# A change to a kernel

A Trainium2 kernel in raw Bass. Each change is traced through the code before it is run; then its result is given, and at the end why.

## The inputs

From the reference program:

~~~python
kernel_name = 'mk_macaron_d1_jaxref_r8_b293f8'
~~~

The reference program's inputs, by name, type and shape:

~~~text
L0_attn_x: float32 [2, 2048, 128]
L0_attn_rope_cos: float32 [508, 4]
L0_attn_rope_sin: float32 [508, 4]
L0_attn_wq: float32 [128, 128]
L0_attn_wk: float32 [128, 128]
L0_attn_wv: float32 [128, 128]
L0_attn_wo: float32 [128, 128]
L0_attn_q_norm_w: float32 [8]
L0_attn_k_norm_w: float32 [8]
L0_ffn_gate_w: float32 [8, 128]
L0_ffn_w_gate: float32 [8, 128, 176]
L0_ffn_w_up: float32 [8, 128, 176]
L0_ffn_w_down: float32 [8, 176, 128]
L0_ffn_sw_gate: float32 [128, 176]
L0_ffn_sw_up: float32 [128, 176]
L0_ffn_sw_down: float32 [176, 128]
L0_ffn_shared_gate_w: float32 [1, 128]
~~~

## The kernel

This version passes the check below. Parts that the changes do not touch are left out, as marked.

~~~python
from contextlib import ExitStack
import concourse.bass as bass
from concourse import mybir
F32 = mybir.dt.float32
F32R = mybir.dt.float32r
BF16 = mybir.dt.bfloat16
ALU = mybir.AluOpType
ACT = mybir.ActivationFunctionType
AX = mybir.AxisListType
P = 128
D = 128
BATCH, SEQ = 2, 2048
T = BATCH * SEQ
NT = T // P
BLK = 512
NB = T // BLK
TPB = BLK // P
BPS = SEQ // BLK
E = 8
I = 176
R = (E + 1) * I
CH = -(-R // P)
TAIL = R - (CH - 1) * P
TAIL_UP = P // 2
assert 0 < TAIL <= TAIL_UP and E * I <= (CH - 1) * P
HEADS, HD = 16, 8
HD1 = HD + 1
BH = BATCH * HEADS
PATCH = 508
KT = SEQ // P
LN_EPS, RMS_EPS = 1e-5, 1e-6
BUFS = 3
PROBS = 4
W_DMAS = (3, 2, 3)
PRIME = 1
PAIRS = [(0, 0), (0, 1), (0, 2), (1, 0), (1, 1), (2, 0)]
KR = len(PAIRS) * HD
MR = 3
# ... lines 39 to 41 left out
def flat(a):
    return a[:] if len(a.shape) == 2 else a[:].rearrange("p c d -> p (c d)")
def prime(eng, *sems):
    for s in sems:
        eng.sem_inc(s, PRIME)
def build(nc, x_in, rope_cos, rope_sin, wq, wk, wv, wo, q_norm_w, k_norm_w, gate_w, w_gate, w_up,
          w_down, sw_gate, sw_up, sw_down, shared_gate_w, c_ident, c_expert_rows, c_block_rows,
          c_dim_rows, c_pair_rows, c_head_mean, c_swap, c_rank, out):
    x_dram = x_in.rearrange("b (n p) d -> p (b n) d", p=P)
# ... lines 51 to 58 stand in the diff
            return ctx.enter_context(nc.sbuf_tensor(name, shape, dt))
        def sem(name):
            return ctx.enter_context(nc.semaphore(name))
        ps = ctx.enter_context(nc.psum_tensor("ps", [P, 8, BLK], F32))
        x = sb("x", [P, NT, D])
        stats = sb("stats", [P, NT, 6])
        xnT = [sb("xnT" + part, [P, T], F32R) for part in ("_hi", "_lo")]
        wgate = [sb("wgate" + part, [P, CH * P], F32R) for part in ("_hi", "_lo")]
        wup = [sb("wup" + part, [P, CH * P], F32R) for part in ("_hi", "_lo")]
        wdown = [sb("wdown" + part, [P, CH, D], F32R) for part in ("_hi", "_lo")]
        ident = sb("ident", [P, P])
        identb = sb("identb", [P, P], BF16)
        expert_rows = sb("expert_rows", [3 * (E + 1), CH * P], BF16)
        block_rows = sb("block_rows", [P, NB, P])
        head_mean = sb("head_mean", [P, HEADS])
# ... lines 74 to 79 left out
        woT = sb("woT", [P, D])
        norm_w = sb("norm_w", [P, 2])
        rope = sb("rope", [P, 2, BLK])
        logits = sb("logits", [P, NT, E + 1])
        combT = sb("combT", [3 * (E + 1), T], BF16)
        v = sb("v", [P, BATCH, HEADS, KT, HD])
        q_head = [sb(f"q_head{i}", [P, SEQ], BF16) for i in range(BUFS)]
        k_head = [sb(f"k_head{i}", [P, SEQ], BF16) for i in range(BUFS)]
        vals = [sb(f"vals{i}", [P, KT, 32]) for i in range(BUFS)]
        with ExitStack() as weights_ctx:
            raw_w = [weights_ctx.enter_context(nc.sbuf_tensor("raw_" + w, [P, CH * P], F32))
                     for w in ("wgate", "wup", "wdown")]
            w_loaded = [sem("ld_" + w) for w in ("wgate", "wup", "wdown")]
            loaded = sem("ld_loaded")
            load_phase(nc, sem, sb, locals())
            norm_phase(nc, sem, "n1", ps, x, stats, xnT, ident, gateT, logits,
                       weights=list(zip(raw_w, (wgate, wup, wdown), w_loaded, W_DMAS)),
                       late=(loaded, 16 * 4))
        routing_phase(nc, sem, "r1", ps, logits, rank, identb, combT)
        expert_phase(nc, sem, "e1", ps, x, xnT, wgate, wup, wdown, expert_rows, combT, ident,
                     stats=stats)
        norm_phase(nc, sem, "n2", ps, x, stats, xnT, ident)
        qk_loaded = [sem(f"qk_loaded{i}") for i in range(BUFS)]
# ... lines 103 to 111 stand in the diff
                     out_dram=out_dram)
def load_phase(nc, sem, sb, g):
    ps, ident, raw_w = g["ps"], g["ident"], g["raw_w"]
    x_loaded = [sem(f"ld_x_loaded{i}") for i in range(4)]
    consts = sem("ld_consts")
    filled = sem("ld_filled")
    turned = sem("ld_turned")
    copied = sem("ld_copied")
    lows = sem("ld_lows")
    with ExitStack() as tmp:
        def tb(name, shape, dt=F32):
            return tmp.enter_context(nc.sbuf_tensor(name, shape, dt))
        raw = tb("ld_raw", [P, 4, D])
        raw_gate = tb("ld_gate", [E + 1, D])
        raw_rope = tb("ld_rope", [P, 2, TPB, HD // 2])
        ropeT = tb("ld_ropeT", [HD // 2, 2, BLK])
        rows32 = tb("ld_rows32", [3 * (E + 1), CH * P])
        dim_rows = tb("ld_dim_rows", [HD, P])
        pair_rows = tb("ld_pair_rows", [HD // 2, 2, P])
        raw_nw = tb("ld_nw", [HD, 2])
        first_turned = P - (PATCH - (TPB - 1) * P)
        block = tmp.enter_context(nc.Block())
        @block.sync
        def _(sp):
# ... lines 136 to 151 left out
            w_loaded, loaded = g["w_loaded"], g["loaded"]
# ... lines 153 to 159 left out
            assert full * P == E * I and (CH - full - 1) * P < I <= (CH - full) * P
# ... lines 161 to 165 left out
            sp.dma_start(g["block_rows"][:], g["c_block_rows"]).then_inc(loaded, 16)
            sp.dma_start(g["head_mean"][:], g["c_head_mean"]).then_inc(loaded, 16)
            sp.dma_start(g["swap"][:], g["c_swap"]).then_inc(loaded, 16)
            sp.dma_start(g["rank"][:], g["c_rank"]).then_inc(loaded, 16)
            sp.wait_ge(consts, 16 * 16)
        @block.gpsimd
        def _(pool):
            for i in range(BUFS):
                pool.memset(g["q_head"][i][:], 0.0)
                pool.memset(g["k_head"][i][:], 1.0)
        @block.scalar
        def _(act):
            n = NT // 4
            for i in range(4):
                act.dma_start(g["x"][:, i * n:(i + 1) * n, :],
                              g["x_dram"][:, i * n:(i + 1) * n, :]).then_inc(x_loaded[i], 16)
        @block.tensor
        def _(pe):
            pe.wait_ge(consts, 16 * 16)
            for i in range(4):
                pe.transpose(ps[:, i, 0:D], raw[:, i, :], ident[:]).then_inc(turned, 1)
            pe.transpose(ps[:, 4, 0:E + 1], raw_gate[:], ident[0:E + 1, 0:E + 1]).then_inc(turned, 1)
            pe.matmul(ps[:, 5, 0:2], dim_rows[:], raw_nw[:], start=True, stop=True).then_inc(turned, 1)
            for i in range(2):
                for n in range(TPB):
                    last = pe.transpose(ps[0:HD // 2, 6 + i, n * P:(n + 1) * P], raw_rope[:, i, n, :], ident[:])
                last.then_inc(turned, 1)
            pe.wait_ge(lows, 4)
            for i in range(2):
                pe.wait_ge(copied, 7 + i)
                pe.matmul(ps[:, i, :], pair_rows[:, i, :], ropeT[:, i, :], start=True, stop=True).then_inc(turned, 1)
        @block.vector
        def _(dve):
# ... lines 199 to 206 left out
            for i in range(BUFS):
                dve.memset(g["vals"][i][:, :, HD:HD1], 1.0)
                dve.memset(g["vals"][i][:, :, HD1:32], 0.0)
            for n in range(NT):
                if n % (NT // 4) == 0:
                    dve.wait_ge(x_loaded[n // (NT // 4)], 16)
                dve.bn_stats(g["stats"][:, n, :], g["x"][:, n, :])
# ... lines 214 to 216 left out
            for parts, made in small:
                dve.tensor_copy(parts[HI][:, 0:made.shape[-1]], made).then_inc(copied, 1)
            dve.tensor_copy(g["woT"][:], ps[:, 3, 0:D]).then_inc(copied, 1)
            dve.tensor_scalar(g["norm_w"][:, 0:1], ps[:, 5, 0:1], float(HD) ** -0.5, None, ALU.mult).then_inc(copied, 1)
            for i in range(2):
                dve.wait_ge(turned, 7 + i)
                dve.tensor_copy(ropeT[:, i, :], ps[0:HD // 2, 6 + i, :]).then_inc(copied, 1)
            dve.wait_ge(copied, 4)
            for parts, made in small:
                n = made.shape[-1]
                dve.tensor_tensor(parts[LO][:, 0:n], made, parts[HI][:, 0:n].bitcast(F32), ALU.subtract).then_inc(lows, 1)
            dve.tensor_copy(g["norm_w"][:, 1:2], ps[:, 5, 1:2])
            dve.tensor_copy(g["identb"][:], ident[:])
# ... lines 230 to 233 left out
def norm_phase(nc, sem, tag, ps, x, stats, xnT, ident, gateT=None, logits=None,
# ... lines 235 to 245 left out
    kept = sem(tag + "_kept")
    TURNED, SCORED, BACK, BANKS = 0, 3, 5, 3
    NE = E + 1
    with ExitStack() as tmp:
        def tb(name, shape):
            return tmp.enter_context(nc.sbuf_tensor(f"{tag}_{name}", shape, F32))
# ... lines 252 to 256 left out
        spread = tb("spread", [P, NT])
# ... lines 258 to 261 left out
        scoresT = tb("scoresT", [NE, 2, BLK])
        block = tmp.enter_context(nc.Block())
        @block.vector
        def _(dve):
            even, odd = stats[:, :, 0:3], stats[:, :, 3:6]
            dve.tensor_tensor(total[:], even[:, :, 1], odd[:, :, 1], ALU.add).then_inc(step, 1)
            dve.tensor_tensor(diff[:], even[:, :, 1], odd[:, :, 1], ALU.subtract).then_inc(step, 1)
            dve.tensor_tensor(within[:], even[:, :, 2], odd[:, :, 2], ALU.add).then_inc(step, 1)
            dve.wait_ge(step, 3)
            dve.scalar_tensor_tensor(between[:], diff[:], 0.25, diff[:], ALU.mult, ALU.mult).then_inc(step, 1)
            dve.tensor_scalar(spread[:], within[:], 1.0 / D, LN_EPS, ALU.mult, ALU.add).then_inc(step, 1)
            dve.tensor_scalar(mean[:], total[:], 0.5, None, ALU.mult).then_inc(step, 1)
            dve.wait_ge(step, 6)
            dve.tensor_tensor(var[:], between[:], spread[:], ALU.add).then_inc(step, 1)
            dve.wait_ge(rooted, 1)
            dve.reciprocal(rstd[:], std[:]).then_inc(step, 1)
            dve.wait_ge(step, 8)
            def low(b):
                dve.wait_ge(rounded, b + 1)
                cols = slice(b * BLK, (b + 1) * BLK)
                dve.tensor_tensor(xnT[LO][:, cols], ps[:, TURNED + b % BANKS, :], xnT[HI][:, cols].bitcast(F32),
                                  ALU.subtract).then_inc(rest, 1)
            for b in range(NB):
                if b >= 2:
                    dve.wait_ge(turned, b - 1)
                for j in range(TPB):
                    n = b * TPB + j
                    last = dve.tensor_scalar(xn[:, b % 2, j, :], x[:, n, :], mean[:, n:n + 1], rstd[:, n:n + 1],
                                             ALU.subtract, ALU.mult)
                last.then_inc(normed, 1)
                if b >= 1:
                    low(b - 1)
            low(NB - 1)
        @block.tensor
        def _(pe):
            def route(b):
                pe.wait_ge(rest, b + 1)
                if b >= 2:
                    pe.wait_ge(scored_kept, b - 1)
                for n, (wp, xp) in enumerate(PASSES):
                    last = pe.matmul(ps[:, SCORED + b % 2, :], gateT[wp][:], xnT[xp][:, b * BLK:(b + 1) * BLK],
                                     start=(n == 0), stop=(n == len(PASSES) - 1))
                last.then_inc(scored, 1)
            def turn_back(b):
                pe.wait_ge(scored_kept, b + 1)
                if b >= 2:
                    pe.wait_ge(kept, b - 1)
                for j in range(TPB):
                    last = pe.transpose(ps[:, BACK + b % 2, j * NE:(j + 1) * NE], scoresT[:, b % 2, j * P:(j + 1) * P],
                                        ident[0:NE, 0:NE])
                last.then_inc(back, 1)
            for b in range(NB + 4):
                if b < NB:
                    pe.wait_ge(normed, b + 1)
                    if b >= BANKS:
                        pe.wait_ge(rest, b - BANKS + 1)
                    for j in range(TPB):
                        last = pe.transpose(ps[:, TURNED + b % BANKS, j * P:(j + 1) * P], xn[:, b % 2, j, :], ident[:])
                    last.then_inc(turned, 1)
                if gateT is not None and 2 <= b < NB + 2:
                    route(b - 2)
                if gateT is not None and b >= 4:
                    turn_back(b - 4)
        @block.scalar
        def _(act):
            act.wait_ge(step, 7)
            act.activation(std[:], var[:], ACT.Sqrt).then_inc(rooted, 1)
            for b in range(NB + 4):
                if b < NB:
                    act.wait_ge(turned, b + 1)
                    act.activation(xnT[HI][:, b * BLK:(b + 1) * BLK], ps[:, TURNED + b % BANKS, :], ACT.Copy).then_inc(rounded, 1)
                if gateT is not None and 2 <= b < NB + 2:
                    n = b - 2
                    act.wait_ge(scored, n + 1)
                    if n >= 2:
                        act.wait_ge(back, n - 1)
                    act.activation(scoresT[:, n % 2, :], ps[0:NE, SCORED + n % 2, :], ACT.Copy).then_inc(scored_kept, 1)
                if 1 <= b < 1 + len(weights):
                    raw, parts, arrived, dmas = weights[b - 1]
                    act.wait_ge(arrived, 16 * dmas)
                    act.activation(flat(parts[HI]), raw[:], ACT.Copy).then_inc(w_rounded, 1)
                if gateT is not None and b >= 4:
                    n = b - 4
                    act.wait_ge(back, n + 1)
                    act.activation(logits[:, n * TPB:(n + 1) * TPB, :],
                                   ps[:, BACK + n % 2, 0:TPB * NE].rearrange("p (n e) -> p n e", e=NE),
                                   ACT.Copy).then_inc(kept, 1)
        @block.gpsimd
        def _(pool):
            for i, (raw, parts, _, _) in enumerate(weights):
                pool.wait_ge(w_rounded, i + 1)
                pool.tensor_tensor(flat(parts[LO]), raw[:], flat(parts[HI]).bitcast(F32), ALU.subtract)
        if late is not None:
            @block.sync
            def _(sp):
                sp.wait_ge(*late)
def routing_phase(nc, sem, tag, ps, logits, rank, identb, combT):
# ... lines 359 to 363 left out
    kept = sem(tag + "_kept")
    NE = E + 1
    with ExitStack() as tmp:
        def tb(name, shape, dt=F32):
            return tmp.enter_context(nc.sbuf_tensor(f"{tag}_{name}", shape, dt))
        ex = tb("ex", [P, NT, E])
        ex9 = tb("ex9", [P, NT, 1])
        prob = tb("prob", [P, NT, E])
# ... lines 372 to 379 left out
        block = tmp.enter_context(nc.Block())
# ... lines 381 to 383 left out
        def _(dve):
# ... lines 385 to 419 left out
        def _(act):
            act.activation(ex9[:], logits[:, :, E:NE], ACT.Exp, scale=-1.0).then_inc(exped, 1)
            act.wait_ge(shifted, 1)
            act.activation(ex[:], ex[:], ACT.Exp).then_inc(exped, 1)
            for b in range(NB):
                act.wait_ge(turned, b + 1)
                act.activation(combT[:, b * BLK:(b + 1) * BLK],
                               ps[0:3 * NE, b % 2, :].bitcast(BF16)[:, 0:BLK], ACT.Copy).then_inc(kept, 1)
        @block.tensor
        def _(pe):
            pe.wait_ge(split, 1)
            for b in range(NB):
                if b >= 2:
                    pe.wait_ge(kept, b - 1)
                for j in range(TPB):
                    last = pe.transpose(ps[0:3 * NE, b % 2, :].bitcast(BF16)[:, j * P:(j + 1) * P],
                                        parts[:, b * TPB + j, :, :].rearrange("p a e -> p (a e)"), identb[:])
                last.then_inc(turned, 1)
def expert_phase(nc, sem, tag, ps, x, xnT, wgate, wup, wdown, expert_rows, combT, ident, stats=None,
# ... lines 439 to 441 left out
    spread = sem(tag + "_spread")
# ... lines 443 to 452 left out
    rows = [P] * (CH - 1) + [TAIL]
# ... lines 454 to 457 left out
    with ExitStack() as tmp:
        def tb(name, shape, dt=F32):
            return tmp.enter_context(nc.sbuf_tensor(f"{tag}_{name}", shape, dt))
# ... lines 461 to 465 left out
        block = tmp.enter_context(nc.Block())
        GATE, UP, SPREAD, Y, YT = 0, 2, 4, 6, 7
# ... lines 468 to 475 left out
        def _(pe):
            def up(blk, par, c):
                n, i, cols = blk * CH + c, (par + c) % 2, slice(c * P, (c + 1) * P)
# ... lines 479 to 486 left out
                pe.matmul(ps[:, SPREAD + i, :], expert_rows[:, cols], combT[:, tokens],
                          start=True, stop=True).then_inc(spread, 1)
            def down(blk, par, c):
                pe.wait_ge(hidden_ready, blk * CH + c + 1)
                if c == 0:
                    pe.wait_ge(summed_kept, blk + PRIME)
# ... lines 493 to 502 left out
            def turn(blk, par, last):
# ... lines 504 to 512 left out
                pe.wait_ge(summed_kept, blk + 1 + PRIME)
                pe.wait_ge(added, blk + PRIME)
# ... lines 515 to 519 left out
        def _(act):
            def gate(blk, par, c):
                i = (par + c) % 2
                act.wait_ge(gated, blk * CH + c + 1)
                act.activation(silu[0:rows[c], i, :], ps[0:rows[c], GATE + i, :], ACT.Silu).then_inc(silued, 1)
            def round_hidden(blk, par, c):
                act.wait_ge(weighted, blk * CH + c + 1)
                act.activation(hidden[HI][0:rows[c], slot[par * CH + c], :], full[0:rows[c], (par + c) % 2, :],
                               ACT.Copy).then_inc(rounded, 1)
            def first():
                gate(0, 0, 0)
                gate(0, 0, 1)
                round_hidden(0, 0, 0)
            def turn(blk, par, last):
                for c in range(1, CH + 1):
                    if c + 1 < CH:
                        gate(blk, par, c + 1)
                    elif not last:
                        gate(blk + 1, 1 - par, c + 1 - CH)
                    if c < CH:
                        round_hidden(blk, par, c)
                    elif not last:
                        round_hidden(blk + 1, 1 - par, 0)
                act.wait_ge(summed, blk + 1)
                act.activation(yT[:], ps[:, Y, :], ACT.Copy).then_inc(summed_kept, 1)
            prime(act, summed_kept)
            over_blocks(act, first, turn)
        @block.vector
        def _(dve):
            def weigh(blk, par, c):
# ... lines 550 to 555 left out
                dve.tensor_tensor(prod[0:rows[c], i, :], silu[0:rows[c], i, :], up, ALU.mult).then_inc(product, 1)
                dve.wait_ge(product, n + 1)
                dve.wait_ge(spread, n + 1)
                if not (isinstance(n, int) and n < 2):
                    dve.wait_ge(hidden_ready, n - 1)
                dve.tensor_tensor(full[0:rows[c], i, :], prod[0:rows[c], i, :], ps[0:rows[c], SPREAD + i, :],
                                  ALU.mult).then_inc(weighted, 1)
# ... lines 563 to 565 left out
            def turn(blk, par, last):
# ... lines 567 to 573 left out
                dve.scalar_tensor_tensor(tiles, ps[:, YT, :], 0.5, tiles, ALU.mult, ALU.add).then_inc(added, 1)
                if stats is not None:
                    dve.wait_ge(added, blk + 1 + PRIME)
# ... lines 577 to 582 left out
        def _(pool):
            with pool.Fori(0, NB // 2) as it:
                for n2 in range(2 * CH):
                    pool.wait_ge(rounded, it * 2 * CH + n2 + 1)
                    r = rows[n2 % CH]
                    pool.tensor_tensor(hidden[LO][0:r, slot[n2], :], full[0:r, n2 % 2, :],
                                       hidden[HI][0:r, slot[n2], :].bitcast(F32), ALU.subtract).then_inc(hidden_ready, 1)
        if out_dram is not None:
            @block.sync
            def _(sp):
                with sp.Fori(0, NB) as blk:
                    sp.wait_ge(added, blk + 1 + PRIME)
                    sp.dma_start(out_dram[:, bass.ds(blk * TPB, TPB), :],
                                 x[:, bass.ds(blk * TPB, TPB), :]).then_inc(stored, 16)
                sp.wait_ge(stored, 16 * NB)
def qkv_phase(nc, sem, ps, xnT, weights, norm_w, head_mean, swap, rope, ident, v, q_rows, k_rows,
# ... lines 599 to 606 left out
    inverted = sem("qk_inverted")
    widened = sem("qk_widened")
    spread = sem("qk_spread")
# ... lines 610 to 620 left out
    ORDER = turned_blocks + [n for n in range(NB) if n not in turned_blocks]
    FIRST_DONE = max(ORDER.index(n) for n in range(BPS))
    assert len(turned_blocks) <= 2
# ... lines 624 to 626 left out
    FACTORS = 2 * TPB * HEADS
    with ExitStack() as tmp:
        def tb(name, shape, dt=F32):
            return tmp.enter_context(nc.sbuf_tensor("qk_" + name, shape, dt))
        eps = tb("eps", [P, 1])
        sq = tb("sq", [P, 2, 2, BLK])
        root = tb("root", [P, FACTORS])
        inv = tb("inv", [P, FACTORS])
        rstd = tb("rstd", [P, 2, 2, BLK])
        qn = tb("qn", [P, 2, 2, BLK])
        left = tb("left", [P, 2, 2, BLK])
        parts = tb("parts", [P, 2, 2, 3, BLK], BF16)
        block = tmp.enter_context(nc.Block())
        @block.tensor
        def _(pe):
            def project(m):
                cols = ORDER[m] * BLK
                for i in range(2):
                    if m >= 2:
                        pe.wait_ge(normed, 2 * (m - 2) + i + 1)
                    for n, (wp, xp) in enumerate(PASSES):
                        last = pe.matmul(ps[:, QK + 2 * (m % 2) + i, :], weights[i][wp][:], xnT[xp][:, cols:cols + BLK],
                                         start=(n == 0), stop=(n == len(PASSES) - 1))
                    last.then_inc(projected, 1)
            def project_v(m):
                if m >= 1:
                    pe.wait_ge(v_kept, m)
                for j in range(TPB):
                    tokens = slice(ORDER[m] * BLK + j * P, ORDER[m] * BLK + (j + 1) * P)
# ... lines 656 to 659 left out
            def mean(m):
                if m >= 1:
                    pe.wait_ge(rooted, m)
                for i in range(2):
                    pe.wait_ge(squared, 2 * m + i + 1)
                    for j in range(TPB):
                        at = (i * TPB + j) * HEADS
                        last = pe.matmul(ps[:, MEAN, at:at + HEADS], sq[:, m % 2, i, j * P:(j + 1) * P], head_mean[:],
                                         start=True, stop=True)
                last.then_inc(meaned, 1)
            def spread_back(m, i):
# ... lines 671 to 677 left out
                last.then_inc(spread, 1)
# ... lines 679 to 687 left out
            for m in range(NB):
                mean(m)
                if m < NB - 1:
# ... lines 691 to 693 left out
                if m < NB - 1:
# ... lines 695 to 697 left out
        @block.scalar
        def _(act):
# ... lines 700 to 702 left out
            def keep_v(m):
                act.wait_ge(v_projected, m + 1)
                b, n = divmod(ORDER[m], BPS)
                act.activation(v[:, b, :, n * TPB:(n + 1) * TPB, :].rearrange("p h t d -> p t h d"),
                               ps[:, V, :].rearrange("p (t h d) -> p t h d", t=TPB, h=HEADS),
# ... lines 708 to 712 left out
            for m in range(NB):
                act.wait_ge(meaned, m + 1)
                if m >= 1:
                    act.wait_ge(inverted, m)
                act.activation(root[:], ps[:, MEAN, 0:FACTORS], ACT.Sqrt, bias=eps[:]).then_inc(rooted, 1)
                if m < NB - 1:
                    square(m + 1, 0)
                act.wait_ge(inverted, m + 1)
                for i in range(2):
                    act.activation(rstd[:, m % 2, i, :].rearrange("p (n d) -> p n d", d=HD),
                                   inv[:, i * TPB * HEADS:(i + 1) * TPB * HEADS].unsqueeze(2).broadcast_to([P, TPB * HEADS, HD]),
                                   ACT.Copy).then_inc(widened, 1)
                if m < NB - 1:
                    square(m + 1, 1)
                for i in range(2):
                    act.wait_ge(spread, 2 * m + i + 1)
                    act.activation(rstd[:, m % 2, i, :], ps[:, BACK[i], :], ACT.Copy).then_inc(spread_kept, 1)
                if m < NB - 1:
# ... lines 731 to 736 left out
        @block.vector
        def _(dve):
# ... lines 739 to 748 left out
            for m in range(NB):
# ... lines 750 to 753 left out
                dve.reciprocal(inv[:], root[:]).then_inc(inverted, 1)
                if m >= 1:
                    split(m - 1)
                for i in range(2):
                    dve.wait_ge(spread_kept, 2 * m + i + 1)
                    dve.scalar_tensor_tensor(qn[:, par, i, :], ps[:, QK + 2 * par + i, :], norm_w[:, i:i + 1],
                                             rstd[:, par, i, :], ALU.mult, ALU.mult).then_inc(normed, 1)
                if m < len(turned_blocks):
                    for i in range(2):
                        dve.wait_ge(normed, 2 * m + i + 1)
                        dve.tensor_tensor(left[:, par, i, :], qn[:, par, i, :], rope[:, 0, :], ALU.mult).then_inc(cosed, 1)
                    for i in range(2):
                        dve.wait_ge(swapped, 2 * m + i + 1)
                        dve.tensor_tensor(rstd[:, par, i, :], ps[:, SWAP, :], rope[:, 1, :], ALU.mult).then_inc(sined, 1)
# ... lines 768 to 772 left out
            split(NB - 1)
        @block.gpsimd
        def _(pool):
            for m in range(NB):
                for i in range(2):
                    pool.wait_ge(part1, 2 * m + i + 1)
                    pool.tensor_tensor(parts[:, m % 2, i, 2, :], left[:, m % 2, i, :], parts[:, m % 2, i, 1, :],
                                       ALU.subtract).then_inc(part2, 1)
        @block.sync
        def _(sp):
            for m in range(NB):
                b, n = divmod(ORDER[m], BPS)
                for i, rows in enumerate((q_rows, k_rows)):
                    sp.wait_ge(part2, 2 * m + i + 1)
                    heads = rows[b * HEADS:(b + 1) * HEADS, :, :, n * BLK:(n + 1) * BLK]
                    sp.dma_start(heads.rearrange("h d j t -> (h d) j t"), parts[:, m % 2, i, :, :]).then_inc(stored[m % 2], 16)
                if m == FIRST_DONE:
                    for i in range(2):
                        sp.wait_ge(stored[i], 16 * 2 * len(range(i, m + 1, 2)))
                    for h in range(BUFS):
                        load_head(sp, q_head[h], k_head[h], q_rows[h], k_rows[h], qk_loaded[h])
LOAD_DMAS = 6
assert PAIRS == [(a, b) for a in range(3) for b in range(3 - a)]
def load_head(sp, q, k, q_rows, k_rows, loaded):
    for part in range(3):
        first = PAIRS.index((part, 0))
        times = 3 - part
        rows = slice(first * HD, (first + times) * HD)
# ... lines 801 to 808 stand in the diff
    TURNS = BH - AHEAD
    assert TURNS % BUFS == 0 and STEPS % BUFS == 1
    max_scored = sem("at_max_scored")
    max_reduced = sem("at_max_reduced")
    max_step = sem("at_max_step")
    max_turned = sem("at_max_turned")
    max_kept = sem("at_max_kept")
    max_placed = sem("at_max_placed")
    scored = sem("at_scored")
    exped = sem("at_exped")
# ... lines 819 to 826 stand in the diff
    with ExitStack() as tmp:
        def tb(name, shape, dt=F32):
            return tmp.enter_context(nc.sbuf_tensor("at_" + name, shape, dt))
        prob = tb("prob", [P, PROBS, CHUNKS, BLK])
        mx = tb("mx", [P, KT, CHUNKS])
        neg = tb("neg", [P, KT])
        res = tb("res", [P, KT])
        mparts = tb("mparts", [P, MR, KT], BF16)
        mrows = tb("mrows", [MR * KT, P], BF16)
        sums = tb("sums", [P, BLK])
        block = tmp.enter_context(nc.Block())
        S, M, O, X = 0, 3, 6, 7
        @block.gpsimd
        def _(pool):
            def place(h, i):
                head = v[:].rearrange("p b h t d -> p (b h) t d")[:, h, :, :]
                pool.tensor_copy(vals[i][:, :, 0:HD], head).then_inc(values_placed, 1)
            for i in range(BUFS):
                place(i, i)
            def replace(h, i):
                pool.wait_ge(weighed, (h + 1) * KT + PRIME)
                place(h + BUFS, i)
            with pool.Fori(0, BH // BUFS - 1) as it:
                for i in range(BUFS):
                    replace(it * BUFS + i, i)
            for h in range((BH // BUFS - 1) * BUFS, BH - BUFS):
                replace(h, h % BUFS)
        @block.sync
        def _(sp):
            def place_maxima(h, i):
                sp.wait_ge(max_kept, h + 1)
                sp.dma_start(q[i][MROW:MROW + MR, :], mrows[:]).then_inc(max_placed, 16)
            def store_sums(h):
# ... lines 860 to 867 stand in the diff
                load_head(sp, q[i], k[i], q_rows[h + BUFS], k_rows[h + BUFS], qk_loaded[i])
                store_sums(h)
            prime(sp, sums_stored)
            for i in range(2):
                sp.wait_ge(qk_stored[i], 16 * NB)
            place_maxima(0, 0)
            with sp.Fori(0, BH // BUFS - 1) as it:
                for i in range(BUFS):
                    turn(it * BUFS + i, i)
            for h in range((BH // BUFS - 1) * BUFS, BH):
                if h < BH - BUFS:
                    turn(h, h % BUFS)
                else:
# ... lines 881 to 887 stand in the diff
                for c in range(CHUNKS):
                    n = h * STEPS + g * CHUNKS + c
                    act.wait_ge(scored, n + 1)
                    act.activation(prob[:, g % PROBS, c, :], ps[:, S + (i + g * CHUNKS + c) % BUFS, :],
                                   ACT.Exp).then_inc(exped, 1)
            def keep_sums(h):
                act.wait_ge(weighed, (h + 1) * KT + PRIME)
                act.wait_ge(sums_stored, 16 * SUM_DMAS * h + PRIME)
                act.activation(sums[:], ps[:, O, :], ACT.Copy).then_inc(sums_kept, 1)
            def keep_maxima(h):
                act.wait_ge(max_turned, h + 1 + PRIME)
                if not (isinstance(h, int) and h == 0):
                    act.wait_ge(max_placed, 16 * h)
                act.activation(mrows[:], ps[0:MR * KT, X, 0:P], ACT.Copy).then_inc(max_kept, 1)
            def turn(h, i, last=False):
                for g in range(1, KT):
                    if not (isinstance(h, int) and h == 0 and g < PROBS):
                        act.wait_ge(weighed, h * KT + max(g - PROBS, -1) + 1 + PRIME)
# ... lines 906 to 908 left out
                if not last:
                    act.wait_ge(weighed, (h + 1) * KT - PROBS + 1 + PRIME)
# ... lines 911 to 918 left out
            turn(BH - 2, (BH - 2) % BUFS)
            turn(BH - 1, (BH - 1) % BUFS, last=True)
        @block.tensor
        def _(pe):
            def maxima(h, i, j):
                n, c = h * STEPS + j, j % CHUNKS
                if not (isinstance(n, int) and n < BUFS):
                    pe.wait_ge(max_reduced, n - BUFS + 1)
                pe.matmul(ps[:, M + (i + j) % BUFS, :], q[i][0:MROW, (j // CHUNKS) * P:(j // CHUNKS + 1) * P],
                          k[i][0:MROW, c * BLK:(c + 1) * BLK], start=True, stop=True).then_inc(max_scored, 1)
            def turn_maxima(h):
                pe.wait_ge(max_step, (h + 1) * VSTEPS)
                pe.matmul(ps[0:MR * KT, X, 0:P], mparts[:].rearrange("p a t -> p (a t)"), identb[:],
                          start=True, stop=True).then_inc(max_turned, 1)
            def scores(h, i, g, c):
                n = h * STEPS + g * CHUNKS + c
                if not (isinstance(n, int) and n < BUFS):
                    pe.wait_ge(exped, n - BUFS + 1)
                pe.matmul(ps[:, S + (i + g * CHUNKS + c) % BUFS, :], k[i][:, g * P:(g + 1) * P],
                          q[i][:, c * BLK:(c + 1) * BLK], start=True, stop=True).then_inc(scored, 1)
            def weigh(h, i, g):
                pe.wait_ge(exped, h * STEPS + (g + 1) * CHUNKS)
                if g == 0:
                    pe.wait_ge(values_placed, h + 1)
                    pe.wait_ge(sums_kept, h + PRIME)
                for c in range(CHUNKS):
                    last = pe.matmul(ps[32 * c:32 * c + 32, O, :], vals[i][:, g, :], prob[:, g % PROBS, c, :],
                                     start=(g == 0), stop=(g == KT - 1), skip_group_check=True)
                last.then_inc(weighed, 1)
            def turn(h, i, loads=None, last=False):
                nxt, far = (i + 1) % BUFS, (i + AHEAD) % BUFS
                for g in range(1, KT + 1):
                    if g == LAG + 1 and loads is not None:
                        pe.wait_ge(qk_loaded[far], 16 * LOAD_DMAS * loads)
                    if g == KT and not last:
                        pe.wait_ge(max_placed, 16 * (h + 2))
                    for c in range(CHUNKS):
                        if g < KT:
# ... lines 957 to 959 left out
                        if g <= LAG and not last:
                            maxima(h + 1, nxt, (KT - LAG + g - 1) * CHUNKS + c)
                        elif g > LAG and loads is not None:
                            maxima(h + AHEAD, far, (g - LAG - 1) * CHUNKS + c)
# ... lines 964 to 967 left out
            for h in range(AHEAD):
                pe.wait_ge(qk_loaded[h], 16 * LOAD_DMAS)
                for j in range(STEPS if h == 0 else (KT - LAG) * CHUNKS):
                    maxima(h, h, j)
                    if h == 1 and j == 3 * CHUNKS:
                        turn_maxima(0)
            pe.wait_ge(max_placed, 16)
            for c in range(CHUNKS):
# ... lines 976 to 979 left out
            turn(BH - 2, (BH - 2) % BUFS)
            turn(BH - 1, (BH - 1) % BUFS, last=True)
        @block.vector
        def _(dve):
            def reduce(h, i, j):
                dve.wait_ge(max_scored, h * STEPS + j + 1)
                dve.tensor_reduce(mx[:, j // CHUNKS, j % CHUNKS:j % CHUNKS + 1], ps[:, M + (i + j) % BUFS, :],
                                  AX.X, ALU.max).then_inc(max_reduced, 1)
            def turn(h, i, last=False):
# ... lines 989 to 992 left out
                dve.tensor_reduce(neg[:], mx[:], AX.X, ALU.max, negate=True).then_inc(max_step, 1)
                dve.wait_ge(max_turned, h + PRIME)
                for step in range(1, VSTEPS):
# ... lines 996 to 999 left out
                    if step == 1:
                        dve.tensor_copy(mparts[:, 0, :], neg[:]).then_inc(max_step, 1)
                    elif step == 2:
                        dve.tensor_tensor(res[:], neg[:], mparts[:, 0, :], ALU.subtract).then_inc(max_step, 1)
                    elif step == 3:
                        dve.tensor_copy(mparts[:, 1, :], res[:]).then_inc(max_step, 1)
                    else:
                        dve.tensor_tensor(mparts[:, 2, :], res[:], mparts[:, 1, :], ALU.subtract).then_inc(max_step, 1)
            for j in range(BETWEEN * (VSTEPS - 1)):
                reduce(0, 0, j)
            with dve.Fori(0, TURNS // BUFS) as it:
                for i in range(BUFS):
# ... lines 1012 to 1060 stand in the diff
                    tiles = x[:, n * TPB:(n + 1) * TPB, :].rearrange("p n d -> p (n d)")
                    dve.tensor_tensor(tiles, ps[:, OUT + n % 2, :], tiles, ALU.add).then_inc(added, 1)
                    dve.wait_ge(added, n + 1)
                    for j in range(n * TPB, (n + 1) * TPB):
# ... lines 1065 to 1076 stand in the diff
                    if n >= 2:
                        pe.wait_ge(added, n - 1)
                    for j in range(TPB):
                        last = pe.matmul(ps[:, OUT + n % 2, j * D:(j + 1) * D], oT[:, n % 2, j * P:(j + 1) * P], woT[:],
                                         start=True, stop=True)
                    last.then_inc(projected, 1)
_INS = ["L0_attn_x", "L0_attn_rope_cos", "L0_attn_rope_sin", "L0_attn_wq", "L0_attn_wk", "L0_attn_wv",
        "L0_attn_wo", "L0_attn_q_norm_w", "L0_attn_k_norm_w", "L0_ffn_gate_w", "L0_ffn_w_gate",
        "L0_ffn_w_up", "L0_ffn_w_down", "L0_ffn_sw_gate", "L0_ffn_sw_up", "L0_ffn_sw_down",
        "L0_ffn_shared_gate_w"]
def _constants():
# ... lines 1088 to 1091 left out
    return {
        "ident": np.eye(P, dtype=np.float32),
        "expert_rows": (expert[:, None] == col[None, :] // I).astype(np.float32),
        "block_rows": np.stack([row[:, None] == (b * HEADS + row[None, :] // HD) * BPS + n
                                for b in range(BATCH) for n in range(BPS)], axis=1).astype(np.float32),
        "dim_rows": (np.arange(HD)[:, None] == row[None, :] % HD).astype(np.float32),
        "pair_rows": np.stack([
            (np.arange(HD // 2)[:, None] == row[None, :] % HD // 2).astype(np.float32),
            (np.arange(HD // 2)[:, None] == row[None, :] % HD // 2) * np.where(row % 2 == 0, -1, 1).astype(np.float32),
        ], axis=1).astype(np.float32),
        "head_mean": (row[:, None] // HD == np.arange(HEADS)[None, :]).astype(np.float32) / HD,
# ... lines 1103 to 1105 left out
def kernel(**inputs):
# ... lines 1107 to 1112 left out
    for name in _INS:
        a = _np.ascontiguousarray(inputs[name])
        arrays[f"in_{name}_dram"] = a
        args.append(nc.dram_tensor(f"in_{name}_dram", a.shape, _mybir.dt.from_np(a.dtype), kind="ExternalInput").ap())
    for name, a in _constants().items():
        arrays[f"const_{name}_dram"] = a
        args.append(nc.dram_tensor(f"const_{name}_dram", a.shape, _mybir.dt.from_np(a.dtype), kind="ExternalInput").ap())
    args.append(nc.dram_tensor("out_0_dram", (BATCH, SEQ, D), F32, kind="ExternalOutput").ap())
# ... lines 1121 to 1123 left out
~~~

## The check

Each version is built for the chip and then run in the instruction-level simulator with its race detector on. The run must end, and the outputs must be finite and agree with the reference within bounds. A version can fail by a data race, a semaphore race, a deadlock, NaN or inf, wrong values, a read of memory that it has not written, or a refusal by the build. The simulator fills memory that was never written with NaN and refuses most reads of bytes that still belong to an earlier tile. The race detector takes semaphore waits and drains, with what follows from them, as order. Queue order serves between TensorE's matmuls and transposes, except in the row-tile case below; on another engine it does not order a compute instruction's write after an earlier compute instruction's read, whatever the distance. It also counts as data races, when nothing orders them, two engines on one PSUM bank and 32-partition quadrant, reads included; two matmuls from different row tiles of one tiling mode into one bank and quadrant; and two Pool instructions in which different Q7 cores both read or both write the same 16 partitions, the cores being counted from each operand's start partition. A wait on an engine's compute instruction covers its earlier compute instructions. Most reads of SBUF or PSUM bytes last written under another tensor's name are refused, padding included.

## Change 1, to the kernel above

~~~diff
--- before.py
+++ after.py
@@ -51,8 +51,7 @@
     out_dram = out.rearrange("b (n p) d -> p (b n) d", p=P)
     q_rows = nc.dram_tensor("q_rows", (BH, HD, 3, SEQ), BF16).ap()
     k_rows = nc.dram_tensor("k_rows", (BH, HD, 3, SEQ), BF16).ap()
-    o_rows = nc.dram_tensor("o_rows", (BH, HD, SEQ), F32).ap()
-    den_rows = nc.dram_tensor("den_rows", (BH, 1, SEQ), F32).ap()
+    sum_rows = nc.dram_tensor("sum_rows", (BH, HD1, SEQ), F32).ap()
     nc.disable_value_cache = True
     with ExitStack() as ctx:
         def sb(name, shape, dt=F32):
@@ -103,9 +102,18 @@
         qk_stored = [sem(f"qk_stored{i}") for i in range(2)]
         qkv_phase(nc, sem, ps, xnT, (wqT, wkT, wvT), norm_w, head_mean, swap, rope, ident, v,
                   q_rows, k_rows, q_head, k_head, qk_loaded, qk_stored)
-        attention_phase(nc, sem, ps, v, identb, q_head, k_head, vals, q_rows, k_rows,
-                        qk_loaded, qk_stored, o_rows, den_rows)
-        output_phase(nc, sem, ps, x, stats, woT, block_rows, o_rows, den_rows)
+        with ExitStack() as sums_ctx:
+            o = sums_ctx.enter_context(nc.sbuf_tensor("o", [P, BPS, BLK], F32))
+            den = sums_ctx.enter_context(nc.sbuf_tensor("den", [P, BLK], F32))
+            inv = sums_ctx.enter_context(nc.sbuf_tensor("inv", [P, BLK], F32))
+            sums_stored = sem("sums_stored")
+            o_loaded = [sem(f"o_loaded{b}") for b in range(BATCH)]
+            inverted = sem("inverted")
+            attention_phase(nc, sem, ps, v, identb, q_head, k_head, vals, q_rows, k_rows,
+                            qk_loaded, qk_stored, sum_rows, sums_stored, o, den, inv, o_loaded,
+                            inverted)
+            output_phase(nc, sem, ps, x, stats, woT, block_rows, sum_rows, sums_stored, o, den, inv,
+                         o_loaded, inverted)
         norm_phase(nc, sem, "n3", ps, x, stats, xnT, ident, gateT, logits)
         routing_phase(nc, sem, "r3", ps, logits, rank, identb, combT)
         expert_phase(nc, sem, "e3", ps, x, xnT, wgate, wup, wdown, expert_rows, combT, ident,
@@ -801,8 +809,16 @@
         same = q_rows[:, part, :].unsqueeze(0).broadcast_to([times, HD, SEQ])
         sp.dma_start(q[rows, :], same).then_inc(loaded, 16)
         sp.dma_start(k[rows, :], k_rows[:, 0:times, :].rearrange("d j t -> j d t")).then_inc(loaded, 16)
+SUM_DMAS = BPS
+ROWS_OF_BATCH = HEADS * BPS
+def load_sums(sp, b, sum_rows, o, den, loaded):
+    heads = sum_rows[b * HEADS:(b + 1) * HEADS]
+    sp.dma_start(den[b * ROWS_OF_BATCH:(b + 1) * ROWS_OF_BATCH, :],
+                 heads[:, HD, :].rearrange("h (n t) -> h n t", n=BPS)).then_inc(loaded, 16)
+    for n in range(BPS):
+        sp.dma_start(o[:, n, :], heads[:, 0:HD, n * BLK:(n + 1) * BLK]).then_inc(loaded, 16)
 def attention_phase(nc, sem, ps, v, identb, q, k, vals, q_rows, k_rows, qk_loaded, qk_stored,
-                    o_rows, den_rows):
+                    sum_rows, sums_stored, o, den, inv, o_loaded, inverted):
     CHUNKS = SEQ // BLK
     STEPS = KT * CHUNKS
     AHEAD, LAG = 2, 9
@@ -819,8 +835,6 @@
     weighed = sem("at_weighed")
     values_placed = sem("at_values_placed")
     sums_kept = sem("at_sums_kept")
-    sums_stored = sem("at_sums_stored")
-    SUM_DMAS = 2 * CHUNKS
     VSTEPS = 5
     BETWEEN = 2
     TURN_MAXIMA = LAG + 3
@@ -860,8 +874,7 @@
                 sp.wait_ge(sums_kept, h + 1 + PRIME)
                 for c in range(CHUNKS):
                     cols = slice(c * BLK, (c + 1) * BLK)
-                    sp.dma_start(o_rows[h][:, cols], sums[32 * c:32 * c + HD, :]).then_inc(sums_stored, 16)
-                    sp.dma_start(den_rows[h][:, cols], sums[32 * c + HD:32 * c + HD1, :]).then_inc(sums_stored, 16)
+                    sp.dma_start(sum_rows[h][:, cols], sums[32 * c:32 * c + HD1, :]).then_inc(sums_stored, 16)
             def turn(h, i):
                 place_maxima(h + 1, (i + 1) % BUFS)
                 sp.wait_ge(weighed, (h + 1) * KT + PRIME)
@@ -881,7 +894,8 @@
                     if h < BH - 1:
                         place_maxima(h + 1, (h + 1) % BUFS)
                     store_sums(h)
-            sp.wait_ge(sums_stored, 16 * SUM_DMAS * BH + PRIME)
+                if h == BH - 2:
+                    load_sums(sp, 0, sum_rows, o, den, o_loaded[0])
         @block.scalar
         def _(act):
             def exps(h, i, g):
@@ -1012,49 +1026,38 @@
                     turn(it * BUFS + i, i)
             for h in range(TURNS, BH):
                 turn(h, h % BUFS, last=(h == BH - 1))
-def output_phase(nc, sem, ps, x, stats, woT, block_rows, o_rows, den_rows):
-    den_loaded = sem("op_den_loaded")
-    loaded = [sem(f"op_loaded{i}") for i in range(2)]
-    inverted = sem("op_inverted")
+            dve.wait_ge(o_loaded[0], 16 * (1 + BPS))
+            dve.reciprocal(inv[0:ROWS_OF_BATCH, :], den[0:ROWS_OF_BATCH, :]).then_inc(inverted, 1)
+def output_phase(nc, sem, ps, x, stats, woT, block_rows, sum_rows, sums_stored, o, den, inv, o_loaded,
+                 inverted):
     spread = sem("op_spread")
     divided = sem("op_divided")
     projected = sem("op_projected")
     added = sem("op_added")
     SPREAD, OUT = 0, 2
-    assert BH * BPS == P
     with ExitStack() as tmp:
-        def tb(name, shape):
-            return tmp.enter_context(nc.sbuf_tensor("op_" + name, shape, F32))
-        o = tb("o", [P, NB, BLK])
-        den = tb("den", [P, BLK])
-        inv = tb("inv", [P, BLK])
-        oT = tb("oT", [P, 2, BLK])
+        oT = tmp.enter_context(nc.sbuf_tensor("op_oT", [P, 2, BLK], F32))
+        o_second = tmp.enter_context(nc.sbuf_tensor("op_o_second", [P, BPS, BLK], F32))
         block = tmp.enter_context(nc.Block())
-        def load(eng, blk):
-            b, n = divmod(blk, BPS)
-            eng.dma_start(o[:, blk, :], o_rows[b * HEADS:(b + 1) * HEADS, :, n * BLK:(n + 1) * BLK]).then_inc(loaded[blk % 2], 16)
+        def rows(blk):
+            b = blk // BPS
+            return slice(b * ROWS_OF_BATCH, (b + 1) * ROWS_OF_BATCH)
         @block.sync
         def _(sp):
-            sp.dma_start(den[:], den_rows.rearrange("h a (n t) -> (h a n) t", n=BPS)).then_inc(den_loaded, 16)
-            for blk in range(0, NB, 2):
-                load(sp, blk)
-                sp.wait_ge(loaded[0], 16 * (blk // 2 + 1))
-        @block.scalar
-        def _(act):
-            for blk in range(1, NB, 2):
-                load(act, blk)
-                act.wait_ge(loaded[1], 16 * (blk // 2 + 1))
+            sp.wait_ge(sums_stored, 16 * SUM_DMAS * BH + PRIME)
+            load_sums(sp, 1, sum_rows, o_second, den, o_loaded[1])
         @block.vector
         def _(dve):
-            dve.wait_ge(den_loaded, 16)
-            dve.reciprocal(inv[:], den[:]).then_inc(inverted, 1)
             for blk in range(NB + 1):
+                if blk == BPS:
+                    dve.wait_ge(o_loaded[1], 16 * (1 + BPS))
+                    dve.reciprocal(inv[rows(blk), :], den[rows(blk), :]).then_inc(inverted, 1)
                 if blk < NB:
-                    dve.wait_ge(loaded[blk % 2], 16 * (blk // 2 + 1))
                     dve.wait_ge(spread, blk + 1)
                     if blk >= 2:
                         dve.wait_ge(projected, blk - 1)
-                    dve.tensor_tensor(oT[:, blk % 2, :], o[:, blk, :], ps[:, SPREAD + blk % 2, :], ALU.mult).then_inc(divided, 1)
+                    sums = (o, o_second)[blk // BPS][:, blk % BPS, :]
+                    dve.tensor_tensor(oT[:, blk % 2, :], sums, ps[:, SPREAD + blk % 2, :], ALU.mult).then_inc(divided, 1)
                 if blk >= 1:
                     n = blk - 1
                     dve.wait_ge(projected, n + 1)
@@ -1065,12 +1068,13 @@
                         dve.bn_stats(stats[:, j, :], x[:, j, :])
         @block.tensor
         def _(pe):
-            pe.wait_ge(inverted, 1)
             for blk in range(NB + 1):
                 if blk < NB:
+                    pe.wait_ge(inverted, blk // BPS + 1)
                     if blk >= 2:
                         pe.wait_ge(divided, blk - 1)
-                    pe.matmul(ps[:, SPREAD + blk % 2, :], block_rows[:, blk, :], inv[:], start=True, stop=True).then_inc(spread, 1)
+                    pe.matmul(ps[:, SPREAD + blk % 2, :], block_rows[rows(blk), blk, :], inv[rows(blk), :],
+                              start=True, stop=True).then_inc(spread, 1)
                 if blk >= 1:
                     n = blk - 1
                     pe.wait_ge(divided, n + 1)
~~~

### Trace

1. The hunks in order.
 - DRAM: `o_rows` and `den_rows` become `sum_rows` (32, 9, 2048).
 - Caller: `o` [128,4,512], `den` and `inv` [128,512], plus `sums_stored`, `o_loaded[0..1]` and `inverted`, are made before `attention_phase` and live through `output_phase`.
 - New `load_sums`, with SUM_DMAS = 4 and ROWS_OF_BATCH = 64.
 - Attention: the local `sums_stored` and SUM_DMAS = 8 go.
 - `store_sums`: one 9-row DMA per chunk.
 - Sync tail: the final `sums_stored` wait goes, and batch 0 is loaded at h = 30.
 - DVE tail: wait on `o_loaded[0]`, reciprocal of rows 0:64.
 - Output: `oT` and `o_second` are the only temporaries; sync loads batch 1; the ACT loads go; DVE inverts rows 64:128 at blk 4; the spread matmul uses 64 rows.

2. Store layout. `vals` column 8 is 1.0, so bank O holds eight value rows and one denominator row at 32c..32c+8. `sums[32 * c:32 * c + HD1, :]` is [9,512], matching `sum_rows[h][:, cols]`. Four DMAs per head give 64, and ACT waits `16 * SUM_DMAS * h + PRIME`: 1 for h=0, 65 for h=1, 1985 for h=31. Each value needs every earlier store. Closed.

3. Is batch 0 in DRAM when it is loaded? The static sync loop runs h = 27..31. At h=30, `store_sums(30)` waits `sums_kept` >= 32. ACT raised that only after `sums_stored` >= 64*30+1, so heads 0..29 had landed. The load reads heads 0..15. The chain `sums_stored` to `sums_kept` to sync orders it. Stores of heads 30 and 31 touch other rows.

4. Load shapes. `den[0:64]` takes [16,4,512] and `o[:, n, :]` takes [16,8,512] into [128,512]. The head step is now 9*2048, so head and dimension do not merge, but `load_head` already feeds a stepped [times,8,2048] source into a [times*8,2048] destination. Counts agree: 32768 and 65536 elements. Five DMAs give 80 = `16 * (1 + BPS)`.

5. Does DVE's tail wait hang? It stands after the last `turn`. The load needs `sums_kept` for head 30, which comes from ACT and PE, and all DVE maxima precede that wait. No cycle.

6. Output phase. Blocks 0..3 wait `inverted` >= 1 and blocks 4..7 wait >= 2. At blk 4 DVE has already done n=2 and waits only for `o_loaded[1]`, which depends on `sums_stored` >= 2049 = 16*4*32+1. PE waits there before projecting n=3, which DVE wants only later. `block_rows` names row (b*16+head)*4+n, which is b*64+head*4+n, inside `rows(blk)`. Both operands start at partition 0 or 64. The row-64 matmul of blk 4 into bank 0 follows `divided` >= 3, hence the finished matmul of blk 2. No race there.

7. Head 31's store may still read `at_sums` when the output phase begins. `oT` (4096 bytes) and `o_second` (8192) lie at the start of the freed attention area, over `prob`; `at_sums` lies past 32768 bytes. No overlap, and later phases come after sync's wait on `sums_stored`.

8. Space, in bytes per partition during attention. x 16384, stats 768, xnT 32768, three weight pairs 39936, ident 512, identb 256, expert_rows 3328, block_rows 4096, head_mean 64: 98112. The declarations of gateT, wqT, wkT, wvT, swap and rank are left out; by use the first five come to about 4608. woT 512, norm_w 8, rope 4096, logits 1152, combT 8192, v 16384, heads 24576, vals 6144: 163784 plus rank. New: 12288. Attention temporaries: 32768+256+64+64+96+256+2048 = 35552. Total 211624 plus rank, against 224 KiB less 16 KiB, about 208 KiB. About 1,200 bytes remain for rank and padding; tight, but a table of [P,NT,E] (1024) would still fit. The size of rank is not printed.

9. The three new tensors push every `at_` temporary up by 12288. What lay there before? The qkv temporaries start at the same base B: eps 0, sq from 4, root 8196, inv 8708, rstd 9220, qn 17412, left 25604, parts 33796..46084 (about 28 more with padding). Before the change: prob 0..32768, mx to 33024, neg, res, mparts and mrows to 33504, all below `parts`; only `sums` (33504..35552) reached it.
 After the change: prob 12288..45056, mx 45056..45312, neg to 45376, res to 45440, mparts to 45536, mrows to 45792, sums to 47840. So mx, neg, res, mparts and mrows now lie within `parts`, in slot m%2=1, i=1, which spans 43012..46084.

10. Who still uses `parts` at that time? The qkv sync queue ends with m=7: `sp.dma_start(heads.rearrange("h d j t -> (h d) j t"), parts[:, m % 2, i, :, :]).then_inc(stored[m % 2], 16)`. m=7, i=1 is exactly that slot. No printed line of the qkv phase waits for this store: the sync waits stand at `m == FIRST_DONE`, DVE ends with `split(NB - 1)`, and Pool's last `part2` precedes the store. The wait is in attention: `sp.wait_ge(qk_stored[i], 16 * NB)`, which is 128 for eight DMAs per semaphore, on sync only. The block's end orders the engines; the issued DMA finishes when its semaphore says so, and the Trainium skill gives the completion semaphore as the ordering for DMAs.

11. Is the first write to `mx` ordered behind that sync wait? DVE's `reduce(0, 0, 0)` waits `max_scored` >= 1. PE's `maxima(0, 0, 0)` waits `pe.wait_ge(qk_loaded[h], 16 * LOAD_DMAS)`. Those loads were issued in the qkv phase at FIRST_DONE, which waits only for the stores up to then. With at most two blocks moved to the front, the four blocks of batch 0 can be complete before m=7; ORDER's first entries are partly unseen. Even if FIRST_DONE came late, the head loads would have to follow m=7 itself. `turned_blocks` holds at most two entries and ORDER otherwise ascends, so block 7 or 6 is last and FIRST_DONE is at most 5. So `qk_loaded` says nothing about the m=7 store.
 Completion on one queue is not FIFO by the Trainium skill's DMA page, so issue order does not help either.

12. Does `max_placed` close it? It guards `prob`: scores start after `pe.wait_ge(max_placed, 16)`, and `place_maxima(0, 0)` follows sync's `qk_stored` waits, so prob over `parts` is ordered. But mx, neg, mparts and mrows are all written to produce those first maxima, before anything from sync reaches DVE or ACT. The DMA read of `qk_parts` and the DVE write of `at_mx` share bytes with nothing between them.

13. Ranking. The new data path, its counts and row tiles close. Space is tight but appears to fit. The moved layout puts the early maxima buffers under a qkv store whose wait is held back to attention's sync queue. The overlap rests on allocation by stack order from one base, which nested contexts suggest. The hazard would also vanish if the block's end waited for DMAs, and then the deferred `qk_stored` waits would be needless. The forecast is a data race at DVE's first write of `mx`.

Verdict before the run: it fails with a data race (chance of passing: 24 in 100).

### Result

The version read memory that it had not written, or went out of bounds.

~~~text
RuntimeError: Attempt to read data for sbuf tensor qk_parts (id: 103) accessed memory that's potentially conflicting with
  - at_mx (line 843, 
~~~

## Trying a fix

Steps 9 to 12 found this fault: `qk_parts` (id 103) is the source still being read by the m=7, i=1 store, and `at_mx` (line 843) is the tensor over it. The message is cut after that line. The vector queue needs the `qk_stored` waits before its first reduce.

~~~diff
--- before.py
+++ after.py
@@ -1020,4 +1020,6 @@
                     else:
                         dve.tensor_tensor(mparts[:, 2, :], res[:], mparts[:, 1, :], ALU.subtract).then_inc(max_step, 1)
+            for i in range(2):
+                dve.wait_ge(qk_stored[i], 16 * NB)
             for j in range(BETWEEN * (VSTEPS - 1)):
                 reduce(0, 0, j)
~~~

Both waits ask for 128, the full count of eight stores per semaphore, so `mx`, `neg`, `res` and `mparts` are written after all reads of `parts`. `mrows` follows through `max_step` and `max_turned`; `prob` and `sums` follow `max_placed`. The stores depend on nothing in attention, so no deadlock arises, and space is unchanged. The remaining risk is a fault in the output phase that the first run never reached. Chance of passing: 86 in 100.

The patched version passed the check.

The pass confirms that the missing `qk_stored` order was the fault, and the check found no second one; the patched version was not run on a chip. The patch cures it, though only `qk_stored[1]` counts the store under `mx`. It gives up the overlap of the first maxima reductions with the last qkv stores. Allocating `prob` after `mx` to `mrows`, with `sums` still behind it, is another place to mend.

## Why change 1 failed

The check refuses most reads of bytes last written under another tensor's name. Before the change, `mx` to `mrows` ended at 33504, below `parts` at 33796; only `sums` reached it, and its first write came behind the sync queue's waits. A chip can be harmed: by the Trainium skill's DMA page only the full semaphore count shows a DMA finished, so key rows could take maxima bytes (not run).

The trace in hindsight. Steps 9 to 12 reached the real cause, pair of tensors included. Step 13 went wrong in naming the outcome: "The forecast is a data race at DVE's first write of `mx`." It assumed the missing order would be reported as a race at the write. The check's text also names a refused read, and a store already issued can read after the write, so that outcome should have been weighed beside a data race.

Step 11 also says "block 7 or 6 is last". With 6 and 7 both turned first, block 5 would be last; the bound of 5 on `FIRST_DONE` still holds. The byte totals of steps 8 and 9 recount correctly.

To carry over. When new buffers shift later allocations, compare the new offsets with the sources and destinations of every DMA that may still be in flight from an earlier phase, and check that each first access that conflicts is ordered behind that DMA's completion wait, on whichever queue it stands. If the bytes change tensor name, weigh a refused read as well as a race.
